# A change to a kernel

A Trainium2 kernel in raw Bass. Each change is traced through the code before it is run; then its result is given, and at the end why.

## The inputs

From the reference program:

~~~python
kernel_name = 'mk_prb_d4_jaxref_r8_6595e9'
~~~

The reference program's inputs, by name, type and shape:

~~~text
L0_attn_z: float32 [8, 256, 128]
L0_attn_wq: float32 [128, 64]
L0_attn_wk: float32 [128, 64]
L0_attn_wv: float32 [128, 64]
L0_attn_fcq_w: float32 [64, 1024]
L0_attn_fcq_b: float32 [1024]
L0_attn_fck_w: float32 [64, 1024]
L0_attn_fck_b: float32 [1024]
L0_attn_fcv_w: float32 [64, 1024]
L0_attn_fcv_b: float32 [1024]
L0_attn_fco_w: float32 [1024, 128]
L0_attn_fco_b: float32 [128]
L0_ffn_ln_g: float32 [128]
L0_ffn_ln_b: float32 [128]
L0_ffn_w_qkv_l: float32 [128, 1536]
L0_ffn_w_out_l: float32 [512, 128]
L0_ffn_null_q: float32 [128]
L0_ffn_rt_q: float32 [1, 128]
L0_ffn_rt_kv: float32 [1, 128]
L0_ffn_rms_g: float32 [128]
L0_ffn_w_q_h: float32 [128, 512]
L0_ffn_w_kv_h: float32 [128, 8, 128]
L0_ffn_null_kv: float32 [2, 8, 64]
L0_ffn_w_out_h: float32 [512, 128]
L1_attn_Wq: float32 [256, 128]
L1_attn_Wk: float32 [256, 128]
L1_attn_Wv: float32 [1024, 128]
L1_attn_Wk_enc: float32 [256, 128]
L1_attn_Wv_enc: float32 [1024, 128]
L1_attn_Wout: float32 [128, 1024]
L1_ffn_w_router: float32 [8, 128]
L1_ffn_w1: float32 [8, 128, 176]
L1_ffn_w2: float32 [8, 176, 128]
L1_ffn_w3: float32 [8, 128, 176]
L2_attn_w_qkv: float32 [384, 128]
L2_attn_w_proj: float32 [128, 128]
L2_attn_b_proj: float32 [128]
L2_ffn_Wr: float32 [128, 8]
L2_ffn_W1: float32 [8, 128, 512]
L2_ffn_W2: float32 [8, 512, 128]
L3_attn_W_in: float32 [512, 128]
L3_attn_conv_w: float32 [256, 1, 4]
L3_attn_conv_b: float32 [256]
L3_attn_W_x: float32 [33, 256]
L3_attn_A_log: float32 [256, 16]
L3_attn_D_param: float32 [256]
L3_attn_W_dt: float32 [256, 1]
L3_attn_b_dt: float32 [256]
L3_attn_W_out: float32 [128, 256]
L3_ffn_qweights: int32 [6, 128, 128]
L3_ffn_scales: float32 [6, 128, 8]
L3_ffn_biases: float32 [6, 128]
L3_ffn_lora_a: float32 [6, 32, 128]
L3_ffn_lora_b: float32 [6, 128, 32]
L3_ffn_ln_gamma: float32 [3, 128]
L3_ffn_ln_beta: float32 [3, 128]
~~~

## The kernel

This version passes the check below. Parts that the changes do not touch are left out, as marked.

~~~python
from contextlib import ExitStack, contextmanager
import numpy as np
import concourse.bass as bass
from concourse import mybir
F32 = mybir.dt.float32
I32 = mybir.dt.int32
BF16 = mybir.dt.bfloat16
ALU = mybir.AluOpType
ACT = mybir.ActivationFunctionType
AXX = mybir.AxisListType.X
BATCH, SEQ, DIM = 8, 256, 128
P = 128
TOKENS = BATCH * SEQ
TILES = TOKENS // P
SUB = SEQ // P
CHUNK = 512
CHUNKS = TOKENS // CHUNK
CT = CHUNK // P
LN_EPS = 1e-5
HEADS = 16
HD = 64
PAIRS = HEADS // 2
DESCENTS = 50
# ... lines 24 to 29 stand in the diff
L1_E, L1_H = 8, 176
L1_HC = L1_E * L1_H // P
L2_D = 8
L2_E, L2_F = 8, 512
L2_FC = L2_F // P
L3_IN, L3_N, L3_CONV = 256, 16, 4
# ... lines 36 to 43 left out
def signals(nc, *names):
    with ExitStack() as held:
        sems = {n: held.enter_context(nc.semaphore(n)) for n in names}
        yield Names(**sems)
        for s in sems.values():
            nc.sync.sem_clear(s)
        nc.all_engine_barrier()
class Steps:
    def __init__(self, engine, sem):
        self.engine, self.sem, self.n = engine, sem, 0
    def add(self, instruction):
        instruction.then_inc(self.sem, 1)
        self.n += 1
        return self.n
    def wait(self):
        self.engine.wait_ge(self.sem, self.n)
def bank(k, i):
    return k.psum[i]
def layer_norm_stage(nc, k, loads=(), first=None):
    with signals(nc, "x_loaded", "weights_loaded", "dve_step", "moments_ready", "rstd_ready", "tile_normed", "group_turned", "group_saved") as s:
        with nc.Block() as block:
            @block.sync
            def _(sp):
# ... lines 67 to 69 left out
                for dst, src in loads:
                    sp.dma_start(dst, src).then_inc(s.weights_loaded, 16)
# ... lines 72 to 74 left out
            def _(dve):
# ... lines 76 to 88 left out
                for t in range(TILES):
                    nc.vector.tensor_scalar(k.xn[:, t, :], k.x[:, t, :], k.moments[:, t, 0:1], k.rstd[:, t:t + 1],
                                            ALU.subtract, ALU.mult).then_inc(s.tile_normed, 1)
# ... lines 92 to 103 left out
            def _(act):
                act.wait_ge(s.moments_ready, 1)
                nc.scalar.activation(k.rstd[:, :], k.rstd[:, :], ACT.Sqrt).then_inc(s.rstd_ready, 1)
                for g in range(CHUNKS):
                    act.wait_ge(s.group_turned, g + 1)
                    nc.scalar.activation(k.xnT[:, CHUNK * g:CHUNK * (g + 1)], bank(k, g % 2)[:, :], ACT.Copy).then_inc(s.group_saved, 1)
def layer0_prepare_stage(nc, k, w):
    with signals(nc, "dve_step", "moments_ready", "factors_ready", "light_normed", "rms_normed", "turned", "saved", "logits_made", "logits_saved", "route_dve", "route_act",
                 "fused_made", "fused_saved", "nullw_made", "act_step", "pool_step", "scaled", "values_turned", "values_saved",
                 "folded", "folded_saved", "bias_made", "bias_summed", "bias_added", "mask_cast", "null_weighted") as s:
        with nc.Block() as block:
            @block.vector
            def _(dve):
# ... lines 117 to 133 left out
                for t in range(TILES):
                    if t >= 8:
                        dve.wait_ge(s.turned, (t - 8) // CT + 1)
                    nc.vector.tensor_scalar(k.norm8[:, t % 8, :], k.xn[:, t, :], k.moments[:, t, 0:1], k.rstd[:, t:t + 1],
                                            ALU.subtract, ALU.mult).then_inc(s.light_normed, 1)
# ... lines 139 to 145 left out
                nc.vector.reduce_sum(w.null_w[:, :], product.rearrange("p (h e) -> p h e", e=HD), AXX).then_inc(s.null_weighted, 1)
# ... lines 147 to 151 left out
                for j in range(2):
                    rows = slice(HD * j, HD * (j + 1))
                    nc.vector.tensor_copy(w.wo_folded[rows, :, :].rearrange("p o e -> p (o e)"),
                                          k.psum_all[rows, (2 - 2 * j) * CHUNK:(4 - 2 * j) * CHUNK]).then_inc(s.folded_saved, 1)
# ... lines 156 to 162 left out
                for i in range(1, DESCENTS - BATCH * DESCENTS_PER_SEQ):
                    step.wait()
                    descend_dve_first(nc, k).then_inc(s.route_dve, 1)
                    dve.wait_ge(s.route_act, i)
# ... lines 167 to 170 left out
            def _(act):
# ... lines 172 to 174 left out
                for g in range(2 * CHUNKS):
                    light = g < CHUNKS
                    act.wait_ge(s.turned, g + 1)
                    dst = (w.xlT if light else w.xrT)[:, CHUNK * (g % CHUNKS):CHUNK * (g % CHUNKS + 1)]
                    if light:
                        ins = nc.scalar.activation(dst, bank(k, g % 2)[:, :], ACT.Identity, scale=w.cols[:, 0:1], bias=w.cols[:, 1:2])
                    else:
                        ins = nc.scalar.activation(dst, bank(k, g % 2)[:, :], ACT.Copy, scale=w.cols[:, 2:3])
                    ins.then_inc(s.saved, 1)
                for i in range(4):
                    act.wait_ge(s.fused_made, i + 1)
                    nc.scalar.activation(w.fused[:, i // 2, CHUNK * (i % 2):CHUNK * (i % 2 + 1)], bank(k, 2 + i % 2)[:, :], ACT.Copy,
                                         scale=HD ** -0.5 if i < 2 else 1.0).then_inc(s.fused_saved, 1)
# ... lines 188 to 249 left out
def descend_dve_first(nc, k):
    return nc.vector.tensor_scalar(k.route_arg[:, :], k.logits[:, :], k.neg_a[:, :], k.floor_m[:, :], ALU.min, ALU.subtract)
def descend_dve_a(nc, k):
    return nc.vector.tensor_scalar(k.neg_a[:, :], k.route_log[:, :], k.floor_m[:, :], k.logk[:, :], ALU.add, ALU.subtract)
def descend_dve_m(nc, k):
    return nc.vector.tensor_scalar(k.floor_m[:, :], k.neg_a[:, :], k.logit_max[:, :], None, ALU.min)
PT_LAG, PV_LAG = 2, 3
PAIR_BUF, PAIR_TBUF = 3, 2
PBUF = 4
SEQS = BATCH
def attention_jobs(kind):
    before, at = [], [[] for _ in range(SEQS * HEADS + 6)]
# ... lines 262 to 283 left out
def softmax_attention_stage(nc, k, b, c):
    l0, ffn, l2 = c.kind == "l0", c.kind == "l0ffn", c.kind == "l2"
# ... lines 286 to 288 left out
    SB, TB, OB, JB = (0, 1), (3, 4), (5, 6), (7, 2)
    N = SEQS * HEADS
    before, at = attention_jobs(c.kind)
    order = before + [job for jobs in at for job in jobs]
# ... lines 293 to 297 left out
        what, _, i = job
        if what in ("null_probs", "output") or (ffn and what == "values" and i % 2):
# ... lines 300 to 307 left out
    def nulled(g):
        return ffn and g % HEADS >= PAIRS
# ... lines 310 to 315 left out
    with signals(nc, "x_copied", "job_made", "query_saved", "act_saved_job", "dve_saved_job", "head_keys", "scores_ready",
# ... lines 317 to 319 left out
        def wait_saved(engine, job):
            engine.wait_ge(s.act_saved_job if saver(job) == "act" else s.dve_saved_job, saved_count(job))
        def wait_made(engine, job):
            engine.wait_ge(s.job_made, number[job] + 1)
        with nc.Block() as block:
            @block.gpsimd
            def _(pool):
                def copy_inputs(q):
                    if q >= 2:
                        wait_made(pool, last_input_job(q - 2))
                    cols = bass.ds((b * SEQS + q) * SEQ, SEQ)
                    for i, src in enumerate((c.w.xlT, c.w.xrT) if ffn else (k.xnT,)):
                        nc.gpsimd.tensor_copy(k.xb[:, q % 2, i, :], src[:, cols]).then_inc(s.x_copied, 1)
# ... lines 333 to 453 left out
            def _(act):
                def do(job):
                    what, q, i = job
                    jb = job_bank(job)
                    if what == "pair":
                        wait_made(act, job)
                        nc.scalar.activation(k.queryT[:, i, :], jb[:, 0:SEQ], ACT.Identity, scale=HD ** -0.5, bias=c.qbias(i)).then_inc(s.query_saved, 1)
                    elif saver(job) == "act":
                        wait_made(act, job)
                        if what == "values":
                            act.wait_ge(s.weights_picked, 1)
                            ins = nc.scalar.activation(k.values[:, q % 2, i // 2, CHUNK:2 * CHUNK], jb[:, :], ACT.Copy, scale=k.route_b[:, 2, SUB * q + i // 2:SUB * q + i // 2 + 1])
                        elif what == "null_probs":
                            ins = nc.scalar.activation(k.null_probsT[0:8, :], jb[0:8, 0:SEQ], ACT.Copy)
                        elif ffn:
                            ins = nc.scalar.activation(k.yT[:, :, :].rearrange("p g n -> p (g n)"), jb[:, :], ACT.Copy)
                        else:
                            ins = nc.scalar.activation(k.yT[:, 0, :], jb[:, 0:SEQ], ACT.Identity, bias=c.obias)
                        ins.then_inc(s.act_saved_job, 1)
                def exponentials(g):
# ... lines 474 to 476 left out
                    for t in range(SUB):
                        src = k.masked_scores[:, g % 2, t, :] if masked(g) else k.psum[SB[g % 2]][:, SEQ * t:SEQ * (t + 1)]
# ... lines 479 to 484 left out
                def save_out(o):
                    act.wait_ge(s.values_weighed, per_out * (o + 1))
                    nc.scalar.activation(k.outT[:, o // outs % 2, o % outs, :], k.psum[OB[o % 2]][:, 0:SEQ], ACT.Copy).then_inc(s.out_saved, 1)
                def save_turned(g):
                    act.wait_ge(s.turned, g + 1)
                    if g >= 3:
                        act.wait_ge(s.values_weighed, g - 2)
                    nc.scalar.activation(k.probsT[:, g % 3, :, :].rearrange("p a n -> p (a n)"), k.psum[TB[g % 2]][:, :], ACT.Copy)\
                        .then_inc(s.act_turned, 1)
                def descend(i):
                    act.wait_ge(s.route_dve, i + 1)
                    nc.scalar.activation(k.route_exp[:, :], k.route_arg[:, :], ACT.Exp, accum_out=k.route_sum[:, :]).then_inc(s.act_step, 1)
                    act.wait_ge(s.act_step, i + 1)
                    nc.scalar.activation(k.route_log[:, :], k.route_sum[:, :], ACT.Ln).then_inc(s.route_act, 1)
# ... lines 499 to 513 left out
            def _(dve):
                step = Steps(dve, s.dve_step)
                def add_output(job):
                    _, q, _ = job
                    jb = job_bank(job)
                    tile = (b * SEQS + q) * SUB
                    rows = k.x[:, bass.ds(tile, SUB), :]
                    if not ffn:
                        return nc.vector.tensor_tensor(rows, rows, jb[:, 0:SEQ].rearrange("p (t n) -> p t n", t=SUB), ALU.add)
                    for t in range(SUB):
                        i = SUB * q + t
                        step.add(nc.vector.scalar_tensor_tensor(k.mix[:, t, :], jb[:, SEQ + P * t:SEQ + P * (t + 1)], k.route_b[:, 0, i:i + 1],
                                                                k.x[:, bass.ds(tile + t, 1), :].rearrange("p a n -> p (a n)"),
                                                                ALU.mult, ALU.add))
                    step.wait()
                    for t in range(SUB):
                        i = SUB * q + t
                        step.add(nc.vector.scalar_tensor_tensor(k.mix[:, t, :], c.w.null_q[:, :], k.route_b[:, 1, i:i + 1], k.mix[:, t, :],
                                                                ALU.mult, ALU.add))
                    step.wait()
                    return nc.vector.tensor_tensor(rows, k.mix[:, :, :], jb[:, 0:SEQ].rearrange("p (t n) -> p t n", t=SUB), ALU.add)
                def do(job):
# ... lines 536 to 540 left out
                    if what == "pair":
                        dve.wait_ge(s.query_saved, PAIRS * q + i + 1)
                        for j in range(2):
                            rows = slice(HD * j, HD * (j + 1))
                            dst, src = k.keys[rows, 2 * i + j, :], jb[rows, SEQ:2 * SEQ]
                            if l0:
                                ins = nc.vector.tensor_scalar(dst, src, c.w.kbias[rows, i:i + 1], None, ALU.add)
                            else:
                                ins = nc.vector.tensor_copy(dst, src)
                    elif what == "values":
                        t, half = i // 2, i % 2
                        dst = k.values[:, q % 2, t, CHUNK * half:CHUNK * (half + 1)]
                        if l0:
                            ins = nc.vector.tensor_tensor(dst, jb[:, :], c.w.vbias[:, CHUNK * half:CHUNK * (half + 1)], ALU.add)
                        else:
                            ins = nc.vector.tensor_copy(dst, jb[:, :])
                    elif what == "straight":
                        ins = nc.vector.tensor_tensor(k.rot[:, q % 2, :, :], jb[:, :].rearrange("p (i n) -> p i n", i=2), k.rot_cos[:, :, :], ALU.mult)
                    elif what == "swapped":
                        ins = nc.vector.tensor_tensor(k.rot2[:, :, :], jb[:, :].rearrange("p (i n) -> p i n", i=2), k.rot_sin[:, :, :], ALU.mult)
                        ins.then_inc(s.dve_saved_job, 1)
# ... lines 562 to 564 left out
                    elif what == "narrow_values":
                        ins = nc.vector.tensor_copy(c.w.padded_values[:, q % 2, :, :, 0:L2_D],
                                                    jb[:, 0:SEQ].rearrange("p (t h d) -> p t h d", t=SUB, d=L2_D))
                    else:
                        ins = add_output(job)
                    ins.then_inc(s.dve_saved_job, 1)
                def negmax(g):
# ... lines 572 to 574 left out
                    if masked(g):
                        n = PAIRS * (g // HEADS) + h + 1
                        if g >= 2:
                            dve.wait_ge(s.probs_ready, 2 * (g - 1))
# ... lines 579 to 581 left out
                    if not nulled(g):
                        nc.vector.reduce_max(k.negmax[:, h, :], sb, AXX, negate=True).then_inc(s.negmax_ready, 1)
                        return
                    p, j = h // 2, h % 2
                    if j == 0:
                        dve.wait_ge(s.null_scores, null_pairs(g))
                        nc.vector.tensor_copy(k.null_scores[:, p % 2, :], job_bank(("pair", g // HEADS, p))[:, 0:2 * SUB]).then_inc(s.null_taken, 1)
# ... lines 589 to 592 left out
                    nc.vector.scalar_tensor_tensor(k.negmax[:, h, :], null, -1.0, k.key_negmax[:, :], ALU.mult, ALU.min).then_inc(s.negmax_ready, 1)
                    dve.wait_ge(s.negmax_ready, g + 1)
                    nc.vector.tensor_tensor(k.null_arg[:, h - PAIRS, :], null, k.negmax[:, h, :], ALU.add).then_inc(s.null_args, 1)
                def reciprocal(g):
                    h = g % HEADS
                    dve.wait_ge(s.probs_ready, 2 * (g + 1))
# ... lines 599 to 611 left out
                def save_turned(g):
                    dve.wait_ge(s.turned, g + 1)
                    if g >= 3:
                        dve.wait_ge(s.values_weighed, g - 2)
                    nc.vector.tensor_copy(k.probsT[:, g % 3, :, :].rearrange("p a n -> p (a n)"), k.psum[TB[g % 2]][:, :]).then_inc(s.dve_turned, 1)
                def descend(i):
                    if i >= 1:
                        dve.wait_ge(s.route_act, i)
                        step.add(descend_dve_a(nc, k))
                        step.wait()
                        step.add(descend_dve_m(nc, k))
                        step.wait()
                    if i < SEQS * DESCENTS_PER_SEQ:
                        descend_dve_first(nc, k).then_inc(s.route_dve, 1)
                if ffn:
                    nc.vector.tensor_copy(k.route_b[:, :, :], k.route_w[:, :, bass.ds(b * SEQS * SUB, SEQS * SUB)]).then_inc(s.weights_picked, 1)
                    dve.wait_ge(s.weights_picked, 1)
                for job in before:
                    do(job)
                for g in steps:
                    for job in at[g - 1] if g else []:
                        do(job)
# ... lines 634 to 638 left out
                    if l0 and g % 2 == 0 and g // 2 <= SEQS * DESCENTS_PER_SEQ:
                        descend(g // 2)
                    if 0 <= g - PT_LAG < N and not by_act(g - PT_LAG):
                        save_turned(g - PT_LAG)
                for job in at[steps[-1]]:
                    do(job)
def pair_jobs(ffn):
    before, early, late = [], [[] for _ in range(SEQS * PAIRS + 4)], [[] for _ in range(SEQS * PAIRS + 4)]
    for q in range(SEQS):
        for p in range(PAIRS):
            u = PAIRS * q + p
            (before if u < 2 else early[u - 2]).append(("pair", q, p))
        values = [("values", q, i) for i in range(2 * SUB if ffn else 1)] + [("null_scores", q, 0)] * ffn
# ... lines 652 to 665 stand in the diff
    number = {job: i for i, job in enumerate(order)}
    inputs = 2 if ffn else 1
    jb = k.psum[JB]
    def by_act(job):
        what, _, i = job
        return what == "null_probs" or (what == "values" and ffn and i % 2 == 1)
# ... lines 672 to 689 stand in the diff
            engine.wait_ge(s.job_made, number[job] + 1)
# ... lines 691 to 702 stand in the diff
                    what, q, i = job
                    n = number[job]
                    if n >= 1:
                        wait_saved(pe, order[n - 1])
                    xb = k.xb[:, q % 2]
                    if what in ("pair", "values", "null_scores"):
                        pe.wait_ge(s.x_copied, inputs * (q + 1))
                    if what == "pair":
                        src = xb[:, 1 if ffn and i >= 4 else 0, :]
                        nc.tensor.matmul(jb[:, 0:SEQ], c.wq(i), src, start=True, stop=True)
                        last = nc.tensor.matmul(jb[:, SEQ:2 * SEQ], c.wk(i), src, start=True, stop=True)
                    elif what == "values" and ffn:
                        t, half = i // 2, i % 2
                        last = nc.tensor.matmul(jb[:, :], xb[:, half, P * t:P * (t + 1)], c.wv(half), start=True, stop=True)
                    elif what == "values":
                        for t in range(SUB):
                            last = nc.tensor.matmul(jb[:, HD * t:HD * (t + 1)], xb[:, 0, P * t:P * (t + 1)], c.w.wv[:, :], start=True, stop=True)
                    elif what == "null_scores":
                        for t in range(SUB):
                            last = nc.tensor.matmul(jb[:, PAIRS * t:PAIRS * (t + 1)], xb[:, 1, P * t:P * (t + 1)], c.w.null_w[:, :], start=True, stop=True)
                    elif what == "null_probs":
# ... lines 724 to 756 stand in the diff
                    pe.wait_ge(s.probs_normed, 2 * SUB * (u + 1))
                    for j in range(2):
                        if u >= 1:
                            pe.wait_ge(s.turned_saved, 2 * u - 1 + j)
                        for kt in range(SUB):
                            for t in range(SUB):
                                last = nc.tensor.transpose(k.psum[TA + j][:, SEQ * kt + P * t:SEQ * kt + P * (t + 1)],
                                                           k.probs[:, 2 * (u % PAIR_BUF) + j, t, P * kt:P * (kt + 1)], k.ident[:, :])
                        last.then_inc(s.turned, 1)
                def weigh_values(u):
                    q, p = u // PAIRS, u % PAIRS
                    pe.wait_ge(s.turned_saved, 2 * (u + 1))
                    if p == 0:
                        for i in range(2 * SUB - 2, 2 * SUB) if ffn else range(1):
                            wait_saved(pe, ("values", q, i))
                    if u >= 1:
                        pe.wait_ge(s.out_saved, u)
                    for kt in range(SUB):
                        for j in range(2):
# ... lines 776 to 781 stand in the diff
                    if u < U:
                        scores(u)
                    for job in early[u]:
# ... lines 785 to 790 stand in the diff
                        do(job)
            @block.scalar
            def _(act):
                def do(job):
                    what, q, i = job
                    if not by_act(job):
# ... lines 797 to 816 stand in the diff
                        nc.scalar.activation(k.null_exp[:, u % 2, :], k.null_arg[:, u % 2, :], ACT.Exp).then_inc(s.null_exps, 1)
                def save_turned(u):
                    if u >= PAIR_TBUF:
                        act.wait_ge(s.values_weighed, u - PAIR_TBUF + 1)
                    for j in range(2):
                        act.wait_ge(s.turned, 2 * u + j + 1)
                        nc.scalar.activation(k.probsT[:, 2 * (u % PAIR_TBUF) + j, :, :].rearrange("p a n -> p (a n)"), k.psum[TA + j][:, :], ACT.Copy)\
                            .then_inc(s.turned_saved, 1)
                def save_out(u):
# ... lines 826 to 868 stand in the diff
                        return
                    wait_made(dve, job)
                    if what == "pair":
                        pairs = [(k.queryT[:, i, :], 0), (k.keysT[:, i, :], 1)]
                        for dst, n in pairs:
                            src = jb[:, SEQ * n:SEQ * (n + 1)]
                            if ffn:
                                ins = nc.vector.tensor_copy(dst, src)
                            else:
                                ins = nc.vector.tensor_scalar(dst, src, c.w.qkbias[:, n, i:i + 1], None, ALU.add)
                    elif what == "values" and ffn:
# ... lines 880 to 889 stand in the diff
                    return k.null_scores[:, u // PAIRS % 2, :, h:h + 2].rearrange("p t j -> p j t")
                def four(a):
# ... lines 892 to 908 stand in the diff
                    if nulled(u):
                        n = nulled_count(u)
                        dve.wait_ge(s.null_exps, n)
                        nc.vector.tensor_tensor(k.pair_sum[:, u % 2, :], k.pair_sum[:, u % 2, :], k.null_exp[:, u % 2, :], ALU.add).then_inc(s.sums_ready, 1)
                        dve.wait_ge(s.sums_ready, n)
                    nc.vector.reciprocal(k.pair_recip[:, u % 2, :], k.pair_sum[:, u % 2, :]).then_inc(s.recip_ready, 1)
                    dve.wait_ge(s.recip_ready, u + 1)
                    for j in range(2):
                        for t in range(SUB):
                            piece = k.probs[:, 2 * (u % PAIR_BUF) + j, t, :]
                            i = SUB * j + t
                            nc.vector.tensor_scalar(piece, piece, k.pair_recip[:, u % 2, i:i + 1], None, ALU.mult).then_inc(s.probs_normed, 1)
                    if nulled(u):
                        if u % PAIRS == PAIRS // 2 and u >= PAIRS:
                            wait_made(dve, ("null_probs", u // PAIRS - 1, 0))
# ... lines 924 to 952 stand in the diff
            @block.vector
            def _(dve):
                step = Steps(dve, s.dve_step)
                step.add(nc.vector.tensor_scalar(k.logits[:, :], k.logits[:, :], k.neg_a[:, :], 0.0, ALU.subtract, ALU.min))
                step.wait()
                nc.vector.tensor_scalar(k.logits[:, :], k.logits[:, :], -103.0, None, ALU.max).then_inc(s.scored, 1)
                dve.wait_ge(s.exped, 1)
                step.add(nc.vector.tensor_scalar(k.route_arg[:, :], k.route_exp[:, :], -1.0, 1.0, ALU.mult, ALU.add))
                step.wait()
                nc.vector.tensor_tensor(k.route_arg[:, :], k.route_arg[:, :], k.route_exp[:, :], ALU.add).then_inc(s.weighted, 1)
# ... lines 963 to 967 left out
                for b in range(BATCH):
                    for t in range(SUB):
                        mine = k.route_cols[:, 0, t, b:b + 1]
                        i = SUB * b + t
                        if n >= 2:
                            dve.wait_ge(s.dve_step, step.n - 2)
# ... lines 974 to 981 left out
                selected = k.route_w[:, 0, :]
                step.add(nc.vector.tensor_scalar(selected, k.rank[:, 0, :], float(NQ), None, ALU.is_lt))
                step.add(nc.vector.tensor_scalar(k.route_w[:, 1, :], k.rank[:, 0, :], float(NQ), None, ALU.is_ge))
                step.wait()
                by_token = k.route_cols[:, 1, :, :].rearrange("p t r -> p r t")
                step.add(nc.vector.tensor_tensor(selected.rearrange("p (b t) -> p b t", t=SUB), selected.rearrange("p (b t) -> p b t", t=SUB),
                                                 by_token[:, 0:BATCH, :], ALU.mult))
                step.add(nc.vector.tensor_copy(k.route_w[:, 2, :].rearrange("p (b t) -> p b t", t=SUB), by_token[:, BATCH:2 * BATCH, :]))
            @block.scalar
            def _(act):
                act.wait_ge(s.scored, 1)
                nc.scalar.activation(k.route_exp[:, :], k.logits[:, :], ACT.Exp).then_inc(s.exped, 1)
            @block.sync
            def _(sp):
                sp.wait_ge(s.scored, 1)
                sp.dma_start(k.scratch, k.logits[0:BATCH, :]).then_inc(s.sent, 16)
# ... lines 998 to 1010 left out
def taylor_jobs():
    before, at = [], [[] for _ in range(SEQS * HEADS + 6)]
    for q in range(SEQS):
        g = HEADS * q
        first = [("query", q, 0), ("keys", q, 0), ("enc_keys", q, 0)]
        values = [("values", q, 0), ("values", q, 2), ("enc_values", q, 0)]
# ... lines 1017 to 1023 left out
        for i, job in enumerate([("values", q, 1), ("values", q, 3), ("enc_values", q, 1)]):
# ... lines 1025 to 1028 left out
def taylor_attention_stage(nc, k, b, w):
# ... lines 1030 to 1032 left out
    SB, EB, OB, JB = (0, 1), (2, 3), (4, 5), (6, 7)
    WIDE = SEQ + P
    N = SEQS * HEADS
    before, at = taylor_jobs()
    order = before + [job for jobs in at for job in jobs]
# ... lines 1038 to 1045 left out
    with signals(nc, "x_copied", "job_made", "act_saved_job", "dve_saved_job", "head_query", "scores_ready", "squared", "kernel_ready",
                 "sum_begun", "kernel_summed", "weighed", "dve_step", "out_saved") as s:
        def wait_saved(engine, job):
            engine.wait_ge(s.act_saved_job if saver(job) == "act" else s.dve_saved_job, saved_count(job))
        def wait_made(engine, job):
            engine.wait_ge(s.job_made, number[job] + 1)
        with nc.Block() as block:
            @block.gpsimd
            def _(pool):
                def copy_input(q):
                    if q >= 2:
                        wait_made(pool, ("enc_values", q - 2, 1))
                    nc.gpsimd.tensor_copy(k.xb[:, q % 2, 0, :], k.xnT[:, bass.ds((b * SEQS + q) * SEQ, SEQ)]).then_inc(s.x_copied, 1)
# ... lines 1059 to 1084 left out
            def _(pe):
                def do(job):
                    what, q, i = job
                    n = number[job]
                    if n >= 2:
                        wait_saved(pe, order[n - 2])
# ... lines 1091 to 1130 left out
                def weigh(g):
# ... lines 1132 to 1138 left out
                    rows, cols = slice(HD * (h % 2), HD * (h % 2 + 1)), slice(HD * h, HD * (h + 1))
                    ob = k.psum[OB[o % 2]]
                    A, E = w.kernel[:, g % ABUF, :], w.kernel_enc[:, g % ABUF, :]
# ... lines 1142 to 1157 left out
            def _(act):
                def do(job):
                    what, q, i = job
                    if saver(job) != "act":
                        return
                    wait_made(act, job)
                    jb = job_bank(job)
                    if what == "query":
                        dst, src = k.queryT[:, 2 * (q % 2):2 * (q % 2) + 2, :].rearrange("p c n -> p (c n)"), jb[:, :]
                    elif what == "values":
                        dst, src = k.values[:, q % 2, i // 2, CHUNK * (i % 2):CHUNK * (i % 2 + 1)], jb[:, :]
                    elif what == "enc_values":
                        dst, src = w.v_enc[0:L1_ENC, q % 2, CHUNK * i:CHUNK * (i + 1)], jb[0:L1_ENC, :]
                    else:
                        dst, src = k.yT[:, q % 2, :], jb[:, 0:SEQ]
                    nc.scalar.activation(dst, src, ACT.Copy).then_inc(s.act_saved_job, 1)
# ... lines 1174 to 1187 left out
            def _(dve):
                step = Steps(dve, s.dve_step)
                def do(job):
                    what, q, _ = job
                    if saver(job) != "dve":
                        return
                    wait_made(dve, job)
                    jb = job_bank(job)
                    if what == "keys":
                        ins = nc.vector.tensor_copy(w.kT[:, q % 2, :, :].rearrange("p c n -> p (c n)"), jb[:, :])
                    elif what == "enc_keys":
                        ins = nc.vector.tensor_copy(w.k_encT[:, q % 2, :, :].rearrange("p c n -> p (c n)"), jb[:, 0:2 * L1_ENC])
                    else:
                        rows = k.x[:, bass.ds((b * SEQS + q) * SUB, SUB), :]
                        ins = nc.vector.tensor_tensor(rows, rows, jb[:, 0:SEQ].rearrange("p (t n) -> p t n", t=SUB), ALU.add)
                    ins.then_inc(s.dve_saved_job, 1)
# ... lines 1204 to 1214 left out
                for g in steps:
                    if g < N:
                        dve.wait_ge(s.squared, 2 * (g + 1))
                        A, E = w.kernel[:, g % ABUF, :], w.kernel_enc[0:L1_ENC, g % ABUF, :]
# ... lines 1219 to 1225 left out
def gate_stage(nc, k, w_router, renormalise, zeros=(), picks=None):
    E = 8
# ... lines 1228 to 1306 left out
        last = nc.tensor.transpose(k.psum[7][:, P * j:P * (j + 1)], k.y_chunk[:, P * j:P * (j + 1)], k.ident[:, :])
# ... lines 1308 to 1310 left out
    rows = k.x[:, bass.ds(c * CT, CT), :]
# ... lines 1312 to 1398 left out
HALF = TOKENS // 2
# ... lines 1400 to 1710 left out
def layer3(nc, k, d):
    with ExitStack() as held:
        def sb(name, shape, dt=F32):
            return held.enter_context(nc.sbuf_tensor(name, shape, dt))
# ... lines 1715 to 1732 left out
        with ExitStack() as scan:
            def sc(name, shape):
                return scan.enter_context(nc.sbuf_tensor(name, shape, F32))
# ... lines 1736 to 1745 left out
def layer0(nc, k, d):
    with ExitStack() as held:
        def sb(name, shape):
            return held.enter_context(nc.sbuf_tensor(name, shape, F32))
# ... lines 1750 to 1756 left out
            null_out=sb("null_out", [P, P]), earlier=k.gate_cmp[:, 0:4, :, :].rearrange("p j t e -> p (j t e)").rearrange("p (t n) -> p t n", t=SUB), compare=k.masked_scores[:, :, :, :].rearrange("p i t n -> p (i t) n"),
# ... lines 1758 to 1778 left out
def layer1(nc, k, d):
    with ExitStack() as held:
        def sb(name, shape):
            return held.enter_context(nc.sbuf_tensor(name, shape, F32))
# ... lines 1783 to 1801 left out
def layer2(nc, k, d):
    with ExitStack() as held:
        def sb(name, shape):
            return held.enter_context(nc.sbuf_tensor(name, shape, F32))
# ... lines 1806 to 1827 left out
def build(nc, d, out, layers=4):
    with ExitStack() as held:
        def sb(name, shape, dt=F32):
            return held.enter_context(nc.sbuf_tensor(name, shape, dt))
        k = Names(
            dram=d, scratch=nc.dram_tensor("scratch", (BATCH, SEQ), F32, kind="Internal").ap(),
            psum_all=held.enter_context(nc.psum_tensor("psum_all", [P, 8 * CHUNK], F32)),
            x=sb("x", [P, TILES, P]), xn=sb("xn", [P, TILES, P]), xnT=sb("xnT", [P, TOKENS]), ident=sb("ident", [P, P]),
            stats=sb("stats", [P, TILES, 6]), moments=sb("moments", [P, TILES, 2]), rstd=sb("rstd", [P, TILES]), rms=sb("rms", [P, TILES]),
            logits=sb("logits", [16, SEQ]), logit_max=sb("logit_max", [16, 1]), neg_a=sb("neg_a", [16, 1]), floor_m=sb("floor_m", [16, 1]),
            logk=sb("logk", [16, 1]), route_arg=sb("route_arg", [16, SEQ]), route_exp=sb("route_exp", [16, SEQ]),
            route_sum=sb("route_sum", [16, 1]), route_log=sb("route_log", [16, 1]), route_cols=sb("route_cols", [P, 2, SUB, 16]),
            rank=sb("rank", [P, 2, TILES]), route_w=sb("route_w", [P, 3, TILES]), route_b=sb("route_b", [P, 3, SEQS * SUB]),
            window_rows=sb("window_rows", [P, P], BF16), window_cols=sb("window_cols", [P, SUB * SEQ], BF16), head16=sb("head16", [P, 8]), head8=sb("head8", [P, HEADS]),
# ... lines 1842 to 1845 left out
        k.psum = [k.psum_all[:, CHUNK * i:CHUNK * (i + 1)] for i in range(8)]
        with ExitStack() as attn:
            def sa(name, shape):
                return attn.enter_context(nc.sbuf_tensor(name, shape, F32))
# ... lines 1850 to 1908 left out
        rows = slice(HD * (h % 2), HD * (h % 2 + 1))
# ... lines 1910 to 1934 left out
    scale = np.array([L2_D ** -0.5, 1.0])[None, :, None]
# ... lines 1936 to 1954 left out
    wo = z((4, 32, 4, P), f)
# ... lines 1956 to 1991 left out
~~~

## The check

Each version is built for the chip and then run in the instruction-level simulator with its race detector on. The run must end, and the outputs must be finite and agree with the reference within bounds. A version can fail by a data race, a semaphore race, a deadlock, NaN or inf, wrong values, a read of memory that it has not written, or a refusal by the build. The simulator fills memory that was never written with NaN and refuses most reads of bytes that still belong to an earlier tile.

## Change 1, to the kernel above

~~~diff
--- before.py
+++ after.py
@@ -24,6 +24,7 @@
 NQ, NKV = 128, 256
 KQ, KKV = NQ * 9.0 / 8.0, NKV * 9.0 / 8.0
 DESCENTS_PER_SEQ = 6
+DESCENT_STEPS = BATCH * DESCENTS_PER_SEQ
 L1_FD = 16
 L1_ENC = 64
 L1_EPS = 1e-12
@@ -652,14 +653,13 @@
         for i, job in enumerate(values):
             (before if q == 0 else late[PAIRS * q - 5 + i]).append(job)
         if ffn:
-            late[PAIRS * (q + 1) + 2].append(("null_probs", q, 0))
-        late[PAIRS * (q + 1) + 3].append(("output", q, 0))
+            late[PAIRS * (q + 1) + 1].append(("null_probs", q, 0))
     return before, early, late
 def pair_attention_stage(nc, k, b, c):
     ffn = c.kind == "l0ffn"
     U = SEQS * PAIRS
-    T_AFTER, V_AFTER = 2, 3
-    TA, OB, JB = 4, 6, 7
+    T_AFTER, V_AFTER, O_AFTER = 2, 3, 4
+    YB, TA, OB, JB = 3, 4, 6, 7
     before, early, late = pair_jobs(ffn)
     steps = range(U + 4)
     order = before + [job for u in steps for job in early[u] + late[u]]
@@ -672,18 +672,20 @@
     def saved_count(job):
         return sum(by_act(j) == by_act(job) for j in order[:number[job] + 1])
     def last_input_job(q):
-        return [job for job in order if job[1] == q and not job[0] in ("null_probs", "output")][-1]
+        return [job for job in order if job[1] == q and job[0] != "null_probs"][-1]
     def masked(u):
         return ffn and u % PAIRS < PAIRS // 2
     def nulled(u):
         return ffn and u % PAIRS >= PAIRS // 2
     def nulled_count(u):
         return PAIRS // 2 * (u // PAIRS) + max(u % PAIRS - PAIRS // 2 + 1, 0)
-    def score_banks(u):
-        return k.psum_all[:, 2 * CHUNK * (u % 2):2 * CHUNK * (u % 2 + 1)]
+    def score_bank(u, j):
+        return ((0, 1), (0, 2), (1, 2))[u % 3][j]
+    def heads_in_turn(u):
+        return (1, 0) if u % 3 == 1 else (0, 1)
     with signals(nc, "x_copied", "job_made", "act_saved_job", "dve_saved_job", "scores_ready", "negmax_ready", "key_max_ready", "probs_ready", "null_args",
                  "null_exps", "sums_ready", "recip_ready", "null_weights", "probs_normed", "turned", "turned_saved", "values_weighed", "out_saved",
-                 "weights_picked", "route_dve", "route_act", "act_step", "dve_step") as s:
+                 "output_made", "output_added", "route_pool", "route_act", "act_step", "dve_step", "pool_step") as s:
         def wait_saved(engine, job):
             engine.wait_ge(s.act_saved_job if by_act(job) else s.dve_saved_job, saved_count(job))
         def wait_made(engine, job):
@@ -691,12 +693,31 @@
         with nc.Block() as block:
             @block.gpsimd
             def _(pool):
-                for q in range(SEQS):
+                step = Steps(pool, s.pool_step)
+                def copy_inputs(q):
                     if q >= 2:
                         wait_made(pool, last_input_job(q - 2))
-                    cols = bass.ds((b * SEQS + q) * SEQ, SEQ)
+                    cols = slice(q * SEQ, (q + 1) * SEQ)
                     for i, src in enumerate((c.w.xlT, c.w.xrT) if ffn else (k.xnT,)):
                         nc.gpsimd.tensor_copy(k.xb[:, q % 2, i, :], src[:, cols]).then_inc(s.x_copied, 1)
+                def descend(i):
+                    if i >= 1:
+                        pool.wait_ge(s.route_act, i)
+                        step.add(nc.gpsimd.tensor_scalar(k.neg_a[:, :], k.route_log[:, :], k.floor_m[:, :], k.logk[:, :], ALU.add, ALU.subtract))
+                        step.wait()
+                        step.add(nc.gpsimd.tensor_scalar(k.floor_m[:, :], k.neg_a[:, :], k.logit_max[:, :], None, ALU.min))
+                        step.wait()
+                    if i < DESCENT_STEPS:
+                        nc.gpsimd.tensor_scalar(k.route_arg[:, :], k.logits[:, :], k.neg_a[:, :], k.floor_m[:, :], ALU.min, ALU.subtract)\
+                            .then_inc(s.route_pool, 1)
+                copy_inputs(0)
+                copy_inputs(1)
+                for q in range(SEQS):
+                    if not ffn:
+                        for i in range(PAIRS * q, min(PAIRS * (q + 1), DESCENT_STEPS + 1)):
+                            descend(i)
+                    if q + 2 < SEQS:
+                        copy_inputs(q + 2)
             @block.tensor
             def _(pe):
                 def do(job):
@@ -724,33 +745,20 @@
                         pe.wait_ge(s.null_weights, PAIRS // 2 * (q + 1))
                         for t in range(SUB):
                             last = nc.tensor.transpose(jb[0:8, P * t:P * (t + 1)], k.null_probs[:, t, :], k.ident[:, :])
-                    else:
-                        pe.wait_ge(s.out_saved, PAIRS * (q + 1))
-                        if ffn:
-                            wait_saved(pe, ("null_probs", q, 0))
-                        for g, (o0, o1) in enumerate([(0, 4), (4, 8)] if ffn else [(0, PAIRS)]):
-                            for t in range(SUB):
-                                cols = slice(P * t, P * (t + 1))
-                                dst = jb[:, SEQ * g + P * t:SEQ * g + P * (t + 1)]
-                                for o in range(o0, o1):
-                                    last = nc.tensor.matmul(dst, k.outT[:, q % 2, o, cols], c.wo(o), start=(o == o0), stop=(o == o1 - 1 and g == 0))
-                                if g == 1:
-                                    last = nc.tensor.matmul(dst, k.null_probsT[:, cols], c.w.null_out[:, :], start=False, stop=True)
                     last.then_inc(s.job_made, 1)
                 def scores(u):
                     q, p = u // PAIRS, u % PAIRS
                     wait_saved(pe, ("pair", q, p))
-                    if u >= 2:
-                        pe.wait_ge(s.probs_ready, 2 * SUB * (u - 1))
-                    banks = score_banks(u)
+                    if u >= 1:
+                        pe.wait_ge(s.probs_ready, 2 * SUB * (u - 1) + SUB)
                     if masked(u):
                         for j in range(2):
                             rows = slice(HD * j, HD * (j + 1))
-                            nc.tensor.matmul(banks[:, CHUNK * j:CHUNK * (j + 1)], k.window_rows[rows, :], k.window_cols[rows, :], start=True, stop=False)
+                            nc.tensor.matmul(k.psum[score_bank(u, j)][:, :], k.window_rows[rows, :], k.window_cols[rows, :], start=True, stop=False)
                     for t in range(SUB):
                         for j in range(2):
                             rows = slice(HD * j, HD * (j + 1))
-                            last = nc.tensor.matmul(banks[:, CHUNK * j + SEQ * t:CHUNK * j + SEQ * (t + 1)], k.queryT[rows, p, P * t:P * (t + 1)],
+                            last = nc.tensor.matmul(k.psum[score_bank(u, j)][:, SEQ * t:SEQ * (t + 1)], k.queryT[rows, p, P * t:P * (t + 1)],
                                                     k.keysT[rows, p, :], start=not masked(u), stop=not masked(u) or t == SUB - 1)
                     last.then_inc(s.scores_ready, 1)
                 def turn(u):
@@ -776,6 +784,23 @@
                             last = nc.tensor.matmul(k.psum[OB][HD * j:HD * (j + 1), 0:SEQ], c.value(q, 2 * p + j, kt),
                                                     k.probsT[:, 2 * (u % PAIR_TBUF) + j, kt, :], start=(kt == 0), stop=(kt == SUB - 1))
                     last.then_inc(s.values_weighed, 1)
+                def add_to_output(u):
+                    q, p = u // PAIRS, u % PAIRS
+                    pe.wait_ge(s.out_saved, u + 1)
+                    if p == 0 and q >= 1:
+                        pe.wait_ge(s.output_added, q)
+                    at = SEQ if nulled(u) else 0
+                    for t in range(SUB):
+                        cols = slice(P * t, P * (t + 1))
+                        last = nc.tensor.matmul(k.psum[YB][:, at + P * t:at + P * (t + 1)], k.outT[:, q % 2, p, cols], c.wo(p), start=(p == 0 and t == 0),
+                                                stop=(p == PAIRS - 1 and t == SUB - 1 and not ffn))
+                    if ffn and p == PAIRS - 1:
+                        wait_saved(pe, ("null_probs", q, 0))
+                        for t in range(SUB):
+                            last = nc.tensor.matmul(k.psum[YB][:, SEQ + P * t:SEQ + P * (t + 1)], k.null_probsT[:, P * t:P * (t + 1)], c.w.null_out[:, :],
+                                                    start=False, stop=(t == SUB - 1))
+                    if p == PAIRS - 1:
+                        last.then_inc(s.output_made, 1)
                 for job in before:
                     do(job)
                 for u in steps:
@@ -785,6 +810,8 @@
                         do(job)
                     if 0 <= u - T_AFTER < U:
                         turn(u - T_AFTER)
+                    if 0 <= u - O_AFTER < U:
+                        add_to_output(u - O_AFTER)
                     if 0 <= u - V_AFTER < U:
                         weigh_values(u - V_AFTER)
                     for job in late[u]:
@@ -797,20 +824,19 @@
                         return
                     wait_made(act, job)
                     if what == "values":
-                        act.wait_ge(s.weights_picked, 1)
                         n = SUB * q + i // 2
-                        ins = nc.scalar.activation(k.values[:, q % 2, i // 2, CHUNK:2 * CHUNK], jb[:, :], ACT.Copy, scale=k.route_b[:, 2, n:n + 1])
+                        ins = nc.scalar.activation(k.values[:, q % 2, i // 2, CHUNK:2 * CHUNK], jb[:, :], ACT.Copy, scale=k.route_w[:, 2, n:n + 1])
                     else:
                         ins = nc.scalar.activation(k.null_probsT[0:8, :], jb[0:8, 0:SEQ], ACT.Copy)
                     ins.then_inc(s.act_saved_job, 1)
                 def exponentials(u):
-                    act.wait_ge(s.negmax_ready, u + 1)
                     if u >= PAIR_BUF:
                         act.wait_ge(s.turned, 2 * (u - PAIR_BUF + 1))
-                    for j in range(2):
+                    for n, j in enumerate(heads_in_turn(u)):
+                        act.wait_ge(s.negmax_ready, 2 * u + n + 1)
                         for t in range(SUB):
                             i = SUB * j + t
-                            nc.scalar.activation(k.probs[:, 2 * (u % PAIR_BUF) + j, t, :], score_banks(u)[:, CHUNK * j + SEQ * t:CHUNK * j + SEQ * (t + 1)],
+                            nc.scalar.activation(k.probs[:, 2 * (u % PAIR_BUF) + j, t, :], k.psum[score_bank(u, j)][:, SEQ * t:SEQ * (t + 1)],
                                                  ACT.Exp, bias=k.pair_negmax[:, u % 2, i:i + 1], accum_out=k.pair_sum[:, u % 2, i:i + 1]).then_inc(s.probs_ready, 1)
                     if nulled(u):
                         act.wait_ge(s.null_args, nulled_count(u))
@@ -826,43 +852,44 @@
                     act.wait_ge(s.values_weighed, u + 1)
                     nc.scalar.activation(k.outT[:, u // PAIRS % 2, u % PAIRS, :], k.psum[OB][:, 0:SEQ], ACT.Copy).then_inc(s.out_saved, 1)
                 def descend(i):
-                    act.wait_ge(s.route_dve, i + 1)
+                    act.wait_ge(s.route_pool, i + 1)
                     nc.scalar.activation(k.route_exp[:, :], k.route_arg[:, :], ACT.Exp, accum_out=k.route_sum[:, :]).then_inc(s.act_step, 1)
                     act.wait_ge(s.act_step, i + 1)
                     nc.scalar.activation(k.route_log[:, :], k.route_sum[:, :], ACT.Ln).then_inc(s.route_act, 1)
                 for job in before:
                     do(job)
                 for u in steps:
-                    if 0 <= u - V_AFTER < U:
-                        save_turned(u - V_AFTER)
                     if u < U:
                         exponentials(u)
+                    if 0 <= u - T_AFTER < U:
+                        save_turned(u - T_AFTER)
+                    if 0 <= u - V_AFTER < U:
+                        save_out(u - V_AFTER)
+                    if not ffn and u < DESCENT_STEPS:
+                        descend(u)
                     for job in early[u] + late[u]:
                         do(job)
-                    if not ffn and u < SEQS * DESCENTS_PER_SEQ:
-                        descend(u)
-                    if 0 <= u - V_AFTER < U:
-                        save_out(u - V_AFTER)
             @block.vector
             def _(dve):
                 step = Steps(dve, s.dve_step)
                 def add_output(q):
-                    tile = (b * SEQS + q) * SUB
-                    rows = k.x[:, bass.ds(tile, SUB), :]
+                    tile, yb = q * SUB, k.psum[YB]
+                    rows = k.x[:, tile:tile + SUB, :]
+                    dve.wait_ge(s.output_made, q + 1)
                     if not ffn:
-                        return nc.vector.tensor_tensor(rows, rows, jb[:, 0:SEQ].rearrange("p (t n) -> p t n", t=SUB), ALU.add)
+                        nc.vector.tensor_tensor(rows, rows, yb[:, 0:SEQ].rearrange("p (t n) -> p t n", t=SUB), ALU.add).then_inc(s.output_added, 1)
+                        return
                     for t in range(SUB):
                         i = SUB * q + t
-                        step.add(nc.vector.scalar_tensor_tensor(k.mix[:, t, :], jb[:, SEQ + P * t:SEQ + P * (t + 1)], k.route_b[:, 0, i:i + 1],
-                                                                k.x[:, bass.ds(tile + t, 1), :].rearrange("p a n -> p (a n)"),
-                                                                ALU.mult, ALU.add))
+                        step.add(nc.vector.scalar_tensor_tensor(k.mix[:, t, :], yb[:, SEQ + P * t:SEQ + P * (t + 1)], k.route_w[:, 0, i:i + 1],
+                                                                k.x[:, tile + t, :], ALU.mult, ALU.add))
                     step.wait()
                     for t in range(SUB):
                         i = SUB * q + t
-                        step.add(nc.vector.scalar_tensor_tensor(k.mix[:, t, :], c.w.null_q[:, :], k.route_b[:, 1, i:i + 1], k.mix[:, t, :],
+                        step.add(nc.vector.scalar_tensor_tensor(k.mix[:, t, :], c.w.null_q[:, :], k.route_w[:, 1, i:i + 1], k.mix[:, t, :],
                                                                 ALU.mult, ALU.add))
                     step.wait()
-                    return nc.vector.tensor_tensor(rows, k.mix[:, :, :], jb[:, 0:SEQ].rearrange("p (t n) -> p t n", t=SUB), ALU.add)
+                    nc.vector.tensor_tensor(rows, k.mix[:, :, :], yb[:, 0:SEQ].rearrange("p (t n) -> p t n", t=SUB), ALU.add).then_inc(s.output_added, 1)
                 def do(job):
                     what, q, i = job
                     if by_act(job):
@@ -880,10 +907,8 @@
                         ins = nc.vector.tensor_copy(k.values[:, q % 2, i // 2, 0:CHUNK], jb[:, :])
                     elif what == "values":
                         ins = nc.vector.tensor_copy(k.values[:, q % 2, :, 0:HD], jb[:, 0:SUB * HD].rearrange("p (t n) -> p t n", t=SUB))
-                    elif what == "null_scores":
+                    else:
                         ins = nc.vector.tensor_copy(k.null_scores[:, q % 2, :, :].rearrange("p t h -> p (t h)"), jb[:, 0:SUB * PAIRS])
-                    else:
-                        ins = add_output(q)
                     ins.then_inc(s.dve_saved_job, 1)
                 def null_of(u):
                     h = 2 * (u % PAIRS) - PAIRS
@@ -892,17 +917,20 @@
                     return a.rearrange("p (j t) -> p j t", j=2)
                 def negmax(u):
                     dve.wait_ge(s.scores_ready, u + 1)
-                    src = score_banks(u).rearrange("p (i n) -> p i n", n=SEQ)
+                    for j in heads_in_turn(u):
+                        src = k.psum[score_bank(u, j)][:, :].rearrange("p (t n) -> p t n", t=SUB)
+                        if not nulled(u):
+                            nc.vector.reduce_max(k.pair_negmax[:, u % 2, SUB * j:SUB * (j + 1)], src, AXX, negate=True).then_inc(s.negmax_ready, 1)
+                        else:
+                            nc.vector.reduce_max(k.key_negmax[:, SUB * j:SUB * (j + 1)], src, AXX, negate=True).then_inc(s.key_max_ready, 1)
                     if not nulled(u):
-                        nc.vector.reduce_max(k.pair_negmax[:, u % 2, :], src, AXX, negate=True).then_inc(s.negmax_ready, 1)
                         return
                     n = nulled_count(u)
-                    nc.vector.reduce_max(k.key_negmax[:, :], src, AXX, negate=True).then_inc(s.key_max_ready, 1)
                     wait_saved(dve, ("null_scores", u // PAIRS, 0))
-                    dve.wait_ge(s.key_max_ready, n)
+                    dve.wait_ge(s.key_max_ready, 2 * n)
                     nc.vector.scalar_tensor_tensor(four(k.pair_negmax[:, u % 2, :]), null_of(u), -1.0, four(k.key_negmax[:, :]), ALU.mult, ALU.min)\
-                        .then_inc(s.negmax_ready, 1)
-                    dve.wait_ge(s.negmax_ready, u + 1)
+                        .then_inc(s.negmax_ready, 2)
+                    dve.wait_ge(s.negmax_ready, 2 * (u + 1))
                     nc.vector.tensor_tensor(four(k.null_arg[:, u % 2, :]), null_of(u), four(k.pair_negmax[:, u % 2, :]), ALU.add).then_inc(s.null_args, 1)
                 def normalise(u):
                     dve.wait_ge(s.probs_ready, 2 * SUB * (u + 1))
@@ -924,29 +952,19 @@
                         h = 2 * (u % PAIRS) - PAIRS
                         nc.vector.tensor_tensor(k.null_probs[:, :, h:h + 2].rearrange("p t j -> p j t"), four(k.null_exp[:, u % 2, :]),
                                                 four(k.pair_recip[:, u % 2, :]), ALU.mult).then_inc(s.null_weights, 1)
-                def descend(i):
-                    if i >= 1:
-                        dve.wait_ge(s.route_act, i)
-                        step.add(descend_dve_a(nc, k))
-                        step.wait()
-                        step.add(descend_dve_m(nc, k))
-                        step.wait()
-                    if i < SEQS * DESCENTS_PER_SEQ:
-                        descend_dve_first(nc, k).then_inc(s.route_dve, 1)
-                if ffn:
-                    nc.vector.tensor_copy(k.route_b[:, :, :], k.route_w[:, :, bass.ds(b * SEQS * SUB, SEQS * SUB)]).then_inc(s.weights_picked, 1)
-                    dve.wait_ge(s.weights_picked, 1)
                 for job in before:
                     do(job)
                 for u in steps:
                     if u < U:
                         negmax(u)
+                    for job in early[u]:
+                        do(job)
+                    if u >= O_AFTER and (u - O_AFTER) % PAIRS == PAIRS - 1:
+                        add_output((u - O_AFTER) // PAIRS)
                     if 1 <= u <= U:
                         normalise(u - 1)
-                    for job in early[u] + late[u]:
+                    for job in late[u]:
                         do(job)
-                    if not ffn and u <= SEQS * DESCENTS_PER_SEQ:
-                        descend(u)
 def route_stage(nc, k, w):
     with signals(nc, "dve_step", "scored", "exped", "weighted", "sent", "spread", "turned", "cols_saved") as s:
         with nc.Block() as block:
~~~

### Trace

1. The hunks, in order.
 - `DESCENT_STEPS` = 48 is added.
 - `pair_jobs`: the "output" jobs go, and `null_probs` moves from late[8(q+1)+2] to late[8(q+1)+1].
 - Constants: `O_AFTER` = 4 and `YB` = 3. `last_input_job` loses its "output" test.
 - Scores rotate over banks 0, 1, 2 through `score_bank`, with `heads_in_turn`.
 - Semaphores: `weights_picked` and `route_dve` go; `output_made`, `output_added`, `route_pool`, `pool_step` come.
 - Pool takes the descents, interleaved with `copy_inputs`.
 - - PE: the output job goes, `scores` waits from u=1 and for two more exponentials, `add_to_output` accumulates in bank 3.
 - ACT: the scale comes from `route_w`, exponentials wait per head, and the step is reordered.
 - DVE: `add_output` reads bank 3, `negmax` works per head, early jobs come before `normalise`, and the descents go.

2. Score banks. `return ((0, 1), (0, 2), (1, 2))[u % 3][j]` and `pe.wait_ge(s.probs_ready, 2 * SUB * (u - 1) + SUB)`, which is 4u-2. Does a write reach a bank still being read?
 - u=1 waits for 2: exp(0) head 0 is done, so bank 0 is free; bank 2 is fresh.
 - u=2 waits for 6: all of exp(0) and the first head of exp(1). `heads_in_turn(1)` is (1, 0), so that head is j=1 in bank 2. Banks 1 and 2 are free.
 - u=3 waits for 10: all of exp(1), which frees bank 0, and the first head of exp(2), j=0 in bank 1. Banks 0 and 1 are free.
 - The pattern repeats with period 3; u=63 (63%3=0) waits for 250 and behaves as u=3.
 DVE's reads precede each exponential through `act.wait_ge(s.negmax_ready, 2 * u + n + 1)`. The two heads of one u always have different banks, so the two 64-row tiles of one u never share one. It closes.

3. Counts of `negmax_ready`. An unnulled u gives two increments of 1, in the same `heads_in_turn` order that ACT follows. A nulled u gives one increment of 2 after both heads, so ACT's 2u+1 and 2u+2 are both met then. DVE waits `key_max_ready` at 2n, and two reduces per nulled u give 2n. Is an increment of 2 on a compute instruction legal? The Trainium skill's overview says compute semaphores increment by 1, set beside 16 for DMA; no printed check limits the amount that `then_inc` takes. This stays a small build risk.

4. Small buffers of the softmax.
 - `pair_negmax[u%2]` is rewritten by negmax(u) after scores(u), which waited through all of exp(u-2).
 - `pair_sum[u%2]`: exp(u) follows negmax(u), which DVE issues after normalise(u-2) waited on `recip_ready`.
 - `key_negmax`: the previous reader completed at `dve.wait_ge(s.negmax_ready, 2 * (u + 1))`.
 - `null_arg[u%2]`: normalise(u-2) waited on `null_exps` before negmax(u).
 - `probs`, 3 pairs: exp(u) waits `turned` 2(u-2), which is turn(u-3) finished.
 Shapes: one bank viewed as [128, 2, 256] reduces to [128, 2], at index SUB*j+t, as the exponentials use. It closes.

5. Bank 3. Only the first matmul has start (`p == 0 and t == 0`). Does t=1, or ffn's p=4 at column 256, add onto stale data? The PSUM page says a first matmul clears the bits of the whole 2 KiB bank over the quadrants written; M is 128, so all four. Columns 128-255 at p=0 t=1 find clear bits and overwrite; columns 256-511 at p=4 do the same; later matmuls add. `null_out` adds to 256-511, as it did before. No second start falls in bank 3 until the next q. The final stop is on the last matmul: p=7, t=1 without ffn, or the null matmul t=1 with ffn. Earlier columns without a stop of their own resemble the masked scores' t=0 half, and the bits do not depend on it. DVE reads only what was written: 0-255 without ffn, 0-511 with.

6. Reuse of bank 3. add(8q) waits `output_added` q, incremented by DVE's last `tensor_tensor`. DVE's earlier reads of 256-511 were closed by `step.wait()`. So neither a bank conflict nor an overwrite occurs. Banks 4, 5, 6, 7 stay with turning, outputs and jobs.

7. Is there a cycle? Take step u.
 - PE: scores(u) needs ACT's exp(u-1) first head; turn(u-2) needs normalise(u-2), DVE step u-1; add(u-4) needs save_out(u-4), ACT step u-1; weigh(u-3) needs save_turned(u-3), ACT step u-1.
 - ACT: exp(u) needs negmax(u) and turn(u-3), PE step u-1; save_turned(u-2) needs turn(u-2) and weigh(u-4); save_out(u-3) needs weigh(u-3). All but DVE's negmax(u) lie on PE before the end of step u.
 - DVE: early[u] needs PE's early job, which follows scores(u) and the saves of late[u-1].
 - add_output(q) comes at u=8q+11 and needs add(8q+7), in PE step 8q+11. That one follows turn(8q+9), whose normalise ran at DVE step 8q+10.
 Step 11: u-4=7, q=0; PE's add(7) increments `output_made` to 1; step 12's add(8) waits `output_added` 1, given in DVE step 11. Last: u=67, u-4=63, q=7. `range(U + 4)` reaches 67. No cycle.

8. `null_probs` one step earlier, at late[8q+9]. It needs `null_weights` 4(q+1), whose last comes from normalise(8q+7) at DVE step 8q+8. add(8q+7) at step 8q+11 finds it saved by ACT at step 8q+9. `null_probsT` is next written after a later `job_made`, behind PE's reads, and the TensorE page says MATMULs complete in program order. For q=7 the index is 65, inside 68 lists.

9. Pool descents. Trips: q=0 does i=0..7; q=5 does 40..47; q=6 does `range(48, 49)`; q=7 is empty. That is i=0..48, the former set, with 48 `route_pool` increments against ACT's u=0..47. At i≥1 Pool waits `route_act` i, so ACT has finished with `route_arg` and `route_log`. Each chained write has `step.wait()`, which meets the GpSimd page's warning about consecutive Pool instructions. All operands are SBUF float32 on at most 16 partitions, legal for Pool as memory; the Trainium skill does not forbid `tensor_scalar` there.
 Can the copies be starved? copy_inputs(2) follows descend(7), which needs ACT step 6; the first use is values(2) at late[11]. descend(8) follows copy_inputs(2), which waits pair(0,7), PE early[5]; ACT needs it at step 8. copy_inputs(7), after descend(47), needs ACT step 46; its first use is late[51]. It closes.

10. Indices without b. `SEQS = BATCH` = 8 and `TILES` = 16, so eight sequences of two tiles fill the tensors and only b=0 fits. `k.x[:, tile:tile + SUB, :]` and `q * SEQ` name the same data. `route_w` and `route_b` both have 16 columns; `route_w` is written in `route_stage`, whose `signals` ends in an all-engine barrier. The removed `weights_picked` has no remaining wait in this stage; neither does `route_dve`, since ACT now waits `route_pool`.

11. `outT[q%2, p]`: save_out(u) overwrites what add(u-16) read, and `values_weighed` u+1 comes later on PE than that read. `probsT` has two pairs: save_turned(u) waits `values_weighed` u-1, which is weigh(u-2). Both close. No buffer grows.

12. Weighing. No fault was found. The riskiest access is scores(u) writing a bank shared with the pair before; `2 * SUB * (u - 1) + SUB` with `heads_in_turn` closes it. What remains is the builder's view of the increment of 2 and of the Pool operations. The forecast is a pass.

Verdict before the run: it passes the check (chance of passing: 83 in 100).

### Result

The version passed the check. It also gave the right result on a Trainium2 chip.

## Why change 1 passed

A near version deadlocked:

~~~text
DeadlockException: Deadlock detected!
simulate(): machine quiescent with 48 timeline(s) still parked — deadlock:
  core 0 I-1414: parked on SemWait { wait: SyncWait { sync_type: semaphore, id: 141, ant_name: Some("probs_ready"), wait_mode: sem_ge_imm, wait_value: Some(78), wait_reg: None }, receive_overhead_ns: 29 }
  core 0 I-3123: parked on SemWait { wait: SyncWait { sync_type: semaphore, id: 154, ant_name: Some("route_pool"), wait_mode: sem_ge_imm, wait_value: Some(19), wait_reg: None }, receive_overhead_ns: 8 }
[cut]
~~~

From that version to this one:

~~~diff
--- before.py
+++ after.py
@@ -715,10 +715,8 @@
                 for q in range(SEQS):
                     if not ffn:
-                        for i in range(DESCENTS_PER_SEQ):
-                            descend(DESCENTS_PER_SEQ * q + i)
+                        for i in range(PAIRS * q, min(PAIRS * (q + 1), DESCENT_STEPS + 1)):
+                            descend(i)
                     if q + 2 < SEQS:
                         copy_inputs(q + 2)
-                if not ffn:
-                    descend(DESCENT_STEPS)
             @block.tensor
             def _(pe):
~~~

The easiest place to break is Pool's single in-order stream. `copy_inputs(q + 2)` waits for `last_input_job(q)`, the job `("pair", q, 7)` that PE makes in `early[8q+5]`, and every later descent queues behind that copy.

ACT needs `descend(i)` in step i. The passing line `range(PAIRS * q, min(PAIRS * (q + 1), DESCENT_STEPS + 1))` puts the copy after `descend(8q+7)`. ACT next lacks a descent in step 8q+8, by which time PE can pass `early[8q+5]`.

The near version ran six descents per copy. After `descend(17)` came `copy_inputs(4)`, which waits for `("pair", 2, 7)` in `early[21]`. ACT stopped in step 18 at `route_pool` 19, which is `descend(18)`. PE stopped at `probs_ready` 78 = 4·20-2, in `scores(20)`, which needs the first head of exp(19) in ACT step 19. PE never reached `early[21]`, so Pool never left the copy. Pool's own parked line is cut, so that third link comes from the code.

The deciding rule is the code's: on a stream that waits in order, the copy must not precede a descent needed to make its own job.

The trace in hindsight. The forecast was right. Step 9 decided it: it asked whether Pool's copies can be starved and placed `descend(8)` behind `copy_inputs(2)`, which waits for `early[5]` while ACT needs the descent only in step 8. It worked the trips for copies 2 and 7; the margin repeats every eight steps, so the copies between hold too. Step 7 declared no cycle without Pool, and step 9 supplied that part. The run and the chip settle the two doubts of steps 3 and 12: the increment of 2 on `negmax_ready` and Pool's `tensor_scalar` were accepted and gave right results.

To carry over. When a dependent loop moves onto an engine that also issues waiting copies, find for each copy the step that satisfies its wait, and check that no later item of that stream is needed before that step; try later trips too, since a drift of two per round need not show in the first.
